# A change to a kernel

A Trainium2 kernel in raw Bass. Each change is traced through the code before it is run; then its result is given, and at the end why.

## The inputs

The reference program's inputs, by name, type and shape:

~~~text
x: float32 [6250, 128]
src: int32 [206250]
dst: int32 [206250]
edge_attr_128: float32 [206250, 128]
edge_attr_4: float32 [206250, 4]
edge_attr_8: float32 [206250, 8]
L0_gnn_W_l: float32 [128, 128]
L0_gnn_b_l: float32 [128]
L0_gnn_W_r: float32 [128, 128]
L0_gnn_b_r: float32 [128]
L0_gnn_W_e: float32 [128, 128]
L0_gnn_att: float32 [8, 16]
L0_gnn_b_att: float32 [128]
L0_gnn_W1: float32 [128, 512]
L0_gnn_b1: float32 [512]
L0_gnn_W2: float32 [512, 128]
L0_gnn_b2: float32 [128]
L0_gnn_g1: float32 [128]
L0_gnn_be1: float32 [128]
L0_gnn_g2: float32 [128]
L0_gnn_be2: float32 [128]
L1_gnn_W1_0e: float32 [32, 64]
L1_gnn_W1_1o: float32 [32, 64]
L1_gnn_W_mlp1: float32 [8, 64]
L1_gnn_W_mlp2: float32 [64, 64]
L1_gnn_Wp_00: float32 [64, 32]
L1_gnn_Wp_01: float32 [64, 32]
L1_gnn_Wp_10: float32 [64, 32]
L1_gnn_Wp_11: float32 [64, 32]
L1_gnn_W2_0e: float32 [64, 32]
L1_gnn_W2_1o: float32 [64, 32]
~~~

## The kernel

This version passes the check below. Parts that the changes do not touch are left out, as marked.

~~~python
import numpy as np
from contextlib import ExitStack
import concourse.bass as bass
from concourse import mybir
F32 = mybir.dt.float32
BF16 = mybir.dt.bfloat16
I32 = mybir.dt.int32
ALU = mybir.AluOpType
ACT = mybir.ActivationFunctionType
P = 128
N, E, D, H = 6250, 206250, 128, 8
O = D // H
OX = O + 1
FF = 4 * D
FC = FF // P
MUL, RADIAL, HID = 32, 8, 64
V3 = 3 * MUL
TG = 4
GE = TG * P
G = -(-E // GE)
T = G * TG
E_PAD = G * GE
LINES = max(n for n in range(1, P + 1) if T % n == 0)
TL = T // LINES
NB = 4
BATCHES = -(-(N + P) // (NB * P))
N_PAD = BATCHES * NB * P
BLOCKS = BATCHES * NB + 1
PARTS = 3
NARROW = P // PARTS
U = 8
PEEL = G % U + U
BIG = 1e30
LN_EPS = 1e-5
NODE_ROWS = ("b_att", "b2", "g1", "be1", "g2", "be2")
ERF_BOUND = 4.0
ERF_TOP = (-2.72614225801306e-10, 2.77068142495902e-08, -2.10102402082508e-06, -5.69250639462346e-05,
           -7.34990630326855e-04, -2.95459980854025e-03, -1.60960333262415e-02)
ERF_BOTTOM = (-1.45660718464996e-05, -2.13374055278905e-04, -1.68282697438203e-03, -7.37332916720468e-03, -1.42647390514189e-02)
ERF_LINKS = 5 + 6 + 5 + 3
MIX_C, MIX_S = float(np.cos(np.pi / 8)), float(np.sin(np.pi / 8))
SELF_SCALE = MIX_C / float(np.sqrt(MUL))
FEAT_SCALE = 1.0 / float(np.sqrt(MUL))
CONV_SCALE = MIX_S / float(np.sqrt(2 * MUL) * np.sqrt(32.0) * np.sqrt(2.0))
CONV_SCALE_B = CONV_SCALE / float(np.sqrt(3.0))
class Step:
    def __init__(self, at, i=0, stride=U, turns=False):
        self.at, self.i, self.stride, self.turns = at, i, stride, turns
    def back(self, n):
        return Step(self.at - n, self.i, self.stride, self.turns)
    def index(self, scale=1, plus=0):
        base = self.at * scale + plus
        return self.i * (self.stride * scale) + base if self.turns else base
    def uses(self, n=1, by=1):
        base = (self.at // n + 1) * by
        return self.i * (self.stride // n * by) + base if self.turns else base
    def slot(self, n):
        return self.at % n
def at_least(eng, sem, value):
    if not isinstance(value, int) or value > 0:
        eng.wait_ge(sem, value)
# ... lines 62 to 75 left out
def by_width(eng, narrow, run):
    flag = eng.value_load(narrow[0:1, 0:1], min_val=0, max_val=1)
    with eng.If(flag > 0):
        run(1)
    with eng.Else():
        run(TG)
B = 12
SPAN = 2 * B
FIRST = G % B if G % B else B
LAST = [8, 4]
SIZES = [FIRST] + [B] * ((G - FIRST) // B - 1) + LAST
WHERE = [(s, j) for s, n in enumerate(SIZES) for j in range(n)]
STEADY = B + 7
SHORT = G - sum(LAST)
def message_steps():
    at = []
    for g, (s, j) in enumerate(WHERE):
        soonest = g - j + SIZES[s] - 1 + 8
        if s == 0:
            at.append(soonest + j)
        elif g + STEADY < SHORT:
            at.append(g + STEADY)
        else:
            at.append(max(soonest, SHORT, at[-1] + (at[-2] == at[-1])))
    return at
MESSAGE_AT = message_steps()
LOOP_FROM, AFTER_LOOP = FIRST + 2 * SPAN - 1, sum(LAST) + 1
JOBS = (G - AFTER_LOOP - LOOP_FROM) // SPAN
JB = 3
JN = JB * P
JOB_READS = 3
SETTLED = LOOP_FROM + JOB_READS - (STEADY + 1)
UPD_FROM = JOBS * JB
UPD_BATCHES = -(-(-(-(N + 1) // P) - UPD_FROM) // NB)
FN = NB * P
FIN_JOBS = -(-N // FN)
FIN_EVERY = -(-E * FN // (N * GE))
FIN_AFTER = 3
SAME_SLOT = [sum(SIZES[s % 2:s + 1:2]) for s in range(len(SIZES))]
ROWS = H * B
EARLY = 13
LATER = 11
class Ring:
    def __init__(self, nc, ctx, q):
        self.q = q
        self.idx = ctx.enter_context(nc.sbuf_tensor("ring_idx", [P, 2, B * TG], I32))
        self.rows = ctx.enter_context(nc.sbuf_tensor("ring_rows", [P, SPAN, TG, D], F32))
        self.idx_loaded = [ctx.enter_context(nc.semaphore(f"ring_idx_loaded{b}")) for b in range(2)]
        self.gathered = [ctx.enter_context(nc.semaphore(f"ring_gathered{b}")) for b in range(SPAN)]
        self.pool_turn = ctx.enter_context(nc.semaphore("ring_pool_turn"))
        self.later_loaded = ctx.enter_context(nc.semaphore("ring_later_loaded"))
    def load(self, eng, s, first, n):
        eng.dma_start(self.idx[:, s.slot(2), 0:n * TG], self.q["src_tiles"][:, bass.ds(first.index(TG), n * TG)]).then_inc(self.idx_loaded[s.slot(2)], 16)
    def gather(self, pool, k):
        s, j, _ = place(k)
        b = k.slot(SPAN)
        if j == 0:
            pool.wait_ge(self.idx_loaded[s.slot(2)], s.uses(2, 16))
            pool.sem_inc(self.pool_turn, 1)
        for t in range(TG):
            pool.indirect_dma_start(self.rows[:, b, t, :], None, self.q["xl"][:, :],
                                    bass.IndirectOffsetOnAxis(ap=self.idx[:, s.slot(2), j * TG + t:j * TG + t + 1], axis=0)
                                    ).then_inc(self.gathered[b], 16)
AHEAD = 3
LENT = (FC + 4 * 2) * NB * P // (2 * D)
RADIAL_GROUPS = 4
class Ahead:
    def __init__(self, nc, ctx, sb, q, attn_acc):
        self.q = q
        self.resid = attn_acc[:, :, :, :].rearrange("p t h o -> p t (h o)")[:, :, 0:D]
        self.acc = ctx.enter_context(nc.sbuf_tensor("c_acc_conv", [P, BLOCKS, 2 * D], F32))
        self.edge4 = sb["xT"][:, 0:T * 4].rearrange("p (t c) -> p t c", c=4)
        self.idx = ctx.enter_context(nc.sbuf_tensor("ahead_idx", [P, T], I32))
        self.radial = ctx.enter_context(nc.sbuf_tensor("ahead_radial", [2 * RADIAL, 2, RADIAL_GROUPS, GE // 2], F32))
        self.rows = ctx.enter_context(nc.sbuf_tensor("ahead_rows", [P, U, TG, D], F32))
        self.idx_loaded = ctx.enter_context(nc.semaphore("ahead_idx_loaded"))
        self.radial_loaded = [ctx.enter_context(nc.semaphore(f"ahead_radial_loaded{b}")) for b in range(2)]
        self.rows_gathered = [ctx.enter_context(nc.semaphore(f"ahead_rows_gathered{b}")) for b in range(U)]
        self.pool_turn, self.edge4_loaded = ctx.enter_context(nc.semaphore("ahead_pool_turn")), ctx.enter_context(nc.semaphore("ahead_edge4_loaded"))
    def load_edge4(self, eng):
        eng.dma_start(self.edge4, self.q["edge4_tiles"].rearrange("p (t c) -> p t c", c=4)).then_inc(self.edge4_loaded, 16)
    def load_idx(self, eng):
        eng.dma_start(self.idx[:, :], self.q["src_tiles"][:, 0:T]).then_inc(self.idx_loaded, 16)
    def load_radial(self, eng, k):
        b = k.slot(2 * RADIAL_GROUPS) // RADIAL_GROUPS
        eng.dma_start(self.radial[:, b, :, :].rearrange("p g e -> p (g e)"),
                      self.q["radial_halves"][:, bass.ds(k.index(GE // 2), RADIAL_GROUPS * (GE // 2))]).then_inc(self.radial_loaded[b], 16)
    def gather(self, pool, k):
        for t in range(TG):
            pool.indirect_dma_start(self.rows[:, k.slot(U), t, :], None, self.q["feat"][:, :],
                                    bass.IndirectOffsetOnAxis(ap=self.idx[:, bass.ds(k.index(TG, t), 1)], axis=0)
                                    ).then_inc(self.rows_gathered[k.slot(U)], 16)
def place(g):
    s, j = WHERE[g.at]
    return Step(s, g.i, SPAN // B, g.turns), j, SIZES[s]
def lines_in_slot(s):
    base = 16 * SAME_SLOT[s.at]
    return s.i * (16 * B) + base if s.turns else base
def messages(k, later, live):
    if k.turns:
        return [k.back(STEADY + later)]
    return [Step(g, 0, k.stride) for g, at in enumerate(MESSAGE_AT) if at + later == k.at]
def closing(k, lag, live):
    if not live(lag):
        return None
    s, j, n = place(k.back(lag))
    return (s, n, k.back(lag)) if j == n - 1 else None
def bc(ap, axis, n):
    ap = ap.unsqueeze(axis)
    shape = list(ap.shape)
    shape[axis] = n
    return ap.broadcast_to(shape)
def set_up(nc, sb, q, out, acc, ring):
    with ExitStack() as ctx:
        def tile(name, shape, dt=F32):
            return ctx.enter_context(nc.sbuf_tensor("set_" + name, shape, dt))
        used = []
        def sem(name):
            used.append(ctx.enter_context(nc.semaphore("set_" + name)))
            return used[-1]
        BN = NB * P
        CHUNKS = [0, 1, 4, 7, 10, BATCHES]
        SLOTS = 4
        ROW_SLOTS = 5
        rows = tile("rows", [P, ROW_SLOTS, NB, D])
        parts = tile("parts", [P, SLOTS, NB, PARTS, D], BF16)
        proj = ctx.enter_context(nc.psum_tensor("set_proj", [P, 8, BN], F32))
# ... lines 203 to 208 left out
        CHECKS = JOBS + FIN_JOBS - 1
# ... lines 210 to 220 left out
        def nodes(table, n):
            return q[table][n * BN:(n + 1) * BN, :].rearrange("(t p) f -> p t f", p=P)
        ends = lines[:, 1:].rearrange("p (t e) -> p t e", e=P)
        def in_each(name):
            return q[name].rearrange("(a n) -> a n", a=1).partition_broadcast(P).rearrange("p a n -> p (a n)")
# ... lines 226 to 243 left out
            def _(sp):
                sp.dma_start(sb["W_l"][:, :], q["L0_gnn_W_l"]).then_inc(weights_loaded, 16)
                sp.dma_start(sb["b_l"][:, :], in_each("L0_gnn_b_l")).then_inc(weights_loaded, 16)
                for c, loaded in enumerate(x_loaded):
                    cols = slice(CHUNKS[c] * BN, CHUNKS[c + 1] * BN)
                    sp.dma_start(sb["xT"][:, cols], q["xT"][:, cols]).then_inc(loaded, 16)
                sp.dma_start(sb["W_r"][:, :], q["L0_gnn_W_r"]).then_inc(weights_loaded, 16)
                for n in range(BATCHES):
                    sp.wait_ge(rows_ready, n + 1)
                    sp.dma_start(nodes("xl", n), rows[:, n % ROW_SLOTS, :, :]).then_inc(xl_stored[n % ROW_SLOTS], 16)
                for b in range(ROW_SLOTS):
                    sp.wait_ge(xl_stored[b], 16 * len(range(b, BATCHES, ROW_SLOTS)))
            @block.tensor
            def _(pe):
                pe.wait_ge(weights_loaded, 48)
                for n in range(BATCHES):
                    if n in CHUNKS:
                        pe.wait_ge(x_loaded[CHUNKS.index(n)], 16)
                    at_least(pe, rows_ready, n - 7)
                    for t in range(NB):
                        last = nc.tensor.matmul(proj[:, n % 8, t * D:(t + 1) * D], sb["xT"][:, (n * NB + t) * P:(n * NB + t + 1) * P], sb["W_l"][:, :], start=True, stop=True)
                    last.then_inc(xl_projected, 1)
            @block.scalar
            def _(act):
                ring.load(act, Step(0), Step(0), SIZES[0])
                ring.load(act, Step(1), Step(SIZES[0]), SIZES[1])
# ... lines 270 to 298 left out
        with nc.Block() as block:
# ... lines 300 to 321 left out
            def _(pool):
                for k in range(EARLY):
                    ring.gather(pool, Step(k))
            @block.tensor
            def _(pe):
                for n in range(BATCHES):
                    at_least(pe, parts_ready, n - 7)
                    for t in range(NB):
                        last = nc.tensor.matmul(proj[:, n % 8, t * D:(t + 1) * D], sb["xT"][:, (n * NB + t) * P:(n * NB + t + 1) * P], sb["W_r"][:, :], start=True, stop=True)
                    last.then_inc(xr_projected, 1)
            @block.scalar
            def _(act):
                for n in range(BATCHES + 1):
                    if n < BATCHES:
                        act.wait_ge(xr_projected, n + 1)
                        at_least(act, parts_stored[n % SLOTS], n // SLOTS * 16)
                        nc.scalar.activation(parts[:, n % SLOTS, :, 0, :], proj[:, n % 8, :].rearrange("p (t f) -> p t f", f=D), ACT.Copy).then_inc(high_ready, 1)
                    if n:
                        g = n - 1
                        act.wait_ge(rest_ready, g + 1)
                        nc.scalar.activation(parts[:, g % SLOTS, :, 1, :], proj[:, g % 8, :].rearrange("p (t f) -> p t f", f=D), ACT.Copy).then_inc(mid_ready, 1)
            @block.vector
            def _(dve):
# ... lines 345 to 381 left out
                dve.tensor_scalar(base_all[:, :], base_all[:, :], P - 1, None, ALU.bitwise_and).then_inc(chain, 1)
                dve.reduce_max(widest[:, :], span[:, :], mybir.AxisListType.X).then_inc(chain, 1)
                dve.tensor_scalar(sb["tile_block"][:, :], sb["tile_base"][:, :], P.bit_length() - 1, None, ALU.arith_shift_right)
                dve.wait_ge(chain, 9)
# ... lines 386 to 393 left out
                def by_block(ap):
                    return ap.rearrange("p (s j) -> p s j", j=B)
# ... lines 396 to 403 left out
def attention(nc, sb, q, out, acc, ring):
    with ExitStack() as ctx:
        def tile(name, shape, dt=F32):
            return ctx.enter_context(nc.sbuf_tensor("attn_" + name, shape, dt))
        def bank(name, shape):
            return ctx.enter_context(nc.psum_tensor("attn_" + name, shape, F32))
        def sem(name):
            return ctx.enter_context(nc.semaphore("attn_" + name))
        U = SPAN
        NX = U
        ND = 4
        HX = H * OX
        ENDS, CHAIN, DROPS, FACTORS = TG * ROWS, TG * ROWS + 2 * B, TG * ROWS + 4 * B, TG * ROWS + 4 * B + H
# ... lines 417 to 451 left out
        MS = 13
        max_turns = sem("max_turns")
        T_ENDS, T_CHAIN, T_EXP = 1, 2, 3
        MT = 3
        TAIL = MESSAGE_AT[-1] + 2 - (G - 1)
        PEEL = LOOP_FROM
        END = AFTER_LOOP
# ... lines 459 to 468 left out
        def one_slot(g):
            return g.turns or LOOP_FROM - STEADY - 2 <= g.at < G - AFTER_LOOP - STEADY - 1
        def sums_slot(g):
            return 0 if one_slot(g) else g.slot(2)
        IN_LOOP, AFTER = sums_ps[:, 1, 0:JN], pre_ps[:, 0, 0:JN]
        def by_rows(work):
            return work.rearrange("p (t f) -> p t f", f=D)
# ... lines 476 to 480 left out
        PS = 5
        ROOT = ["spread", "halved", "guess"] + [f"{part}{n}" for n in range(3) for part in ("square", "error", "better")]
        DVE_LINKS = (["den", "inv", "y", "y_x", "y_b", "h_stats", "h_moments"] + ["h_" + link for link in ROOT] + ["h", "turned_h", "h_g1", "h_be1", "h_b2", "v", "v_stats", "v_moments"]
                     + ["v_" + link for link in ROOT] + ["v_norm", "v_g2", "v_x", "v_be2", "x2_stats", "x2_moments"] + ["x2_" + link for link in ROOT] + ["x2", "turned_x2", "feat", "self"])
        AT = {link: n + 1 for n, link in enumerate(DVE_LINKS)}
        DS = len(DVE_LINKS)
        U_Y, U_H, U_HT, U_HIDDEN, U_FFN, U_V, U_VN, U_VE, U_X, U_XT, U_FEAT, U_SELF, U_STORE, U_LOAD = 3, 5, 6, 7, 11, 12, 13, 14, 15, 16, 17, 19, 22, 23
        def node_row(name):
            return bc(sb["node_rows"][:, NODE_ROWS.index(name) * D:(NODE_ROWS.index(name) + 1) * D], 1, JB)
        def job_of(k):
            return Step(0, k.i, 1, True)
        def job_nodes(table, job):
            return q[table][bass.ds(job.index(JN), JN), :].rearrange("(t p) f -> p t f", p=P)
        def job_acc(job):
            return acc[:, bass.ds(job.index(JB), JB), :, :]
        def load_x(sp, job):
            sp.dma_start(x_rows[:, :, :], job_nodes("x_pad", job)).then_inc(x_loaded, 16)
        def job_on_sp(sp, job, u):
            if u == U_STORE:
                sp.wait_ge(job_dve, job.index(DS, AT["feat"]))
                sp.dma_start(job_nodes("feat", job), feat[:, :, :]).then_inc(feat_stored, 16)
            if u == U_LOAD:
                sp.wait_ge(feat_stored, job.uses(1, 16))
                load_x(sp, job.back(-1))
        def hidden_chunk(pe, work, at, c, moving):
            nc.tensor.matmul(work, sb["W1"][:, c * P:(c + 1) * P], moving, start=True, stop=True).then_inc(hidden_ready, 1)
# ... lines 507 to 536 left out
        def job_on_act(act, work, done, u):
            if U_HIDDEN <= u < U_HIDDEN + FC:
                c = u - U_HIDDEN
                act.wait_ge(hidden_ready, done.index(FC, c + 1))
                nc.scalar.activation(hidden[:, c, :], work, ACT.Gelu, bias=sb["b1"][:, c:c + 1]).then_inc(gelu_ready, 1)
        def gelu_on_dve(dve, work, done, c, at):
            u, y, square, top_of, bottom = leaky[:, 0, 0:JN], leaky[:, 1, 0:JN], fifth[:, 0, 0:JN], fifth[:, 1, 0:JN], far[:, 0:JB, :].rearrange("p t e -> p (t e)")
            links = 0
            def after():
                dve.wait_ge(erf_links, at.index(FC * ERF_LINKS, c * ERF_LINKS + links))
# ... lines 547 to 549 left out
            after()
            nc.vector.tensor_scalar(y, u, float(np.sqrt(0.5)), ERF_BOUND, ALU.mult, ALU.min).then_inc(erf_links, 1)
            links += 1
            after()
# ... lines 554 to 586 left out
        def job_on_dve(dve, work, job, settled, u):
            def after(link):
                dve.wait_ge(job_dve, job.index(DS, AT[link]))
            def measure(of):
                for t in range(JB):
                    last = nc.vector.bn_stats(stats[:, t, :], of[:, t, :])
                last.then_inc(job_dve, 1)
            def aggregate():
                dve.sem_inc(aggregate_turn, 1)
                for t in range(JB):
                    last = nc.vector.bn_aggr(moments[:, t, :], stats[:, t, :])
                last.then_inc(job_dve, 1)
# ... lines 599 to 614 left out
            def normalise(of):
                for t in range(JB):
                    last = nc.vector.tensor_scalar(of[:, t, :], of[:, t, :], moments[:, t, 0:1], rstd[:, t:t + 1], ALU.subtract, ALU.mult)
                last.then_inc(job_dve, 1)
            if u == U_Y:
# ... lines 620 to 624 left out
                nc.vector.tensor_tensor(h[:, :, :].rearrange("p t (h o) -> p (t h) o", o=O), job_acc(job)[:, :, :, 0:O].rearrange("p t h o -> p (t h) o"),
                                        bc(den[:, :, :].rearrange("p t h -> p (t h)"), 2, O), ALU.mult).then_inc(job_dve, 1)
                dve.wait_ge(x_loaded, job.uses(1, 16))
                after("y")
# ... lines 629 to 689 left out
        def _(sp):
            def run(wins):
                rows = NARROW * PARTS if wins == 1 else P
                rel_line = q["rel_group"] if wins == 1 else q["rel_tile"]
                def body(k, live):
# ... lines 695 to 698 left out
                    sp.dma_start(rel[0:rows, b, :], rel_line[bass.ds(k.index(GE), GE)].rearrange("(a n) -> a n", a=1)
                                 .partition_broadcast(rows).rearrange("p a n -> p (a n)")).then_inc(rel_loaded[b], 16)
                    sp.dma_start(attrT[:, b, :], q["attrT"][:, bass.ds(k.index(GE), GE)]).then_inc(attr_xr_loaded[b], 16)
                    for w in range(wins):
                        base = sp.value_load(sb["tile_base"][0:1, bass.ds(k.index(TG, w), 1)], min_val=0, max_val=N)
                        if wins == 1:
                            sp.dma_start(xr_win[0:rows, b, 0, 0, :], q["xr_parts"][bass.ds(base, NARROW), :].rearrange("n (c f) -> (n c) f", c=PARTS)).then_inc(attr_xr_loaded[b], 16)
                        else:
                            sp.dma_start(xr_win[:, b, w, :, :], q["xr_parts"][bass.ds(base, rows), :].rearrange("n (c f) -> n c f", c=PARTS)).then_inc(attr_xr_loaded[b], 16)
                    s, j, n = place(k)
                    if j == 0:
# ... lines 710 to 730 left out
        def _(pool):
            def body(k, live):
                if not live(0) or (not k.turns and k.at < EARLY):
                    return
                if k.turns or k.at >= NX:
                    pool.wait_ge(msg_ready, k.back(NX).uses())
                    pool.sem_inc(ring.pool_turn, 1)
                ring.gather(pool, k)
            steps(pool, G, PEEL, U, 0, body, END, True)
        @block.tensor
        def _(pe):
            ident = sb["ident"]
            pe.wait_ge(zeroed, 6)
            def run(wins):
                def body(k, live):
# ... lines 746 to 787 left out
                    if closing(k, 5, live):
# ... lines 789 to 791 left out
                        nc.tensor.matmul(to[:, 0, 0:n], heads_of[:, 0:n * H], left[:, s.slot(2), B - n:B], start=True, stop=True)
                        nc.tensor.matmul(to[:, 1, 0:n], heads_of[:, 0:n * H], right[:, B - n + 1:B + 1], start=True, stop=True).then_inc(max_turns, 1)
                    if closing(k, 7, live):
                        s, n, _ = closing(k, 7, live)
# ... lines 796 to 818 left out
        def _(act):
            def body(k, live):
# ... lines 821 to 833 left out
                for g in messages(k, 0, live):
                    at_least(act, onehot_ready, g.back(1).uses())
                    for t in range(TG):
                        nc.scalar.activation(far[:, t, :], sb["iota"][:, :], ACT.Abs, bias=sb["dst_pos"][:, bass.ds(g.index(TG, t), 1)], scale=-1.0).then_inc(far_ready, 1)
                    act.wait_ge(far_ready, g.uses(1, TG))
                    at_least(act, sums_ready, g.back(2).uses())
# ... lines 840 to 846 left out
        def _(dve):
            ident = sb["ident"]
            dve.memset(att_pad[:, :], 0.0).then_inc(zeroed, 1)
            nc.vector.reduce_sum(head_of[:, :], ident[0:ROWS, 0:ROWS].rearrange("p (j h) -> p h j", h=H), mybir.AxisListType.X).then_inc(zeroed, 1)
            nc.vector.reduce_sum(group_of[:, :], ident[0:ROWS, 0:ROWS].rearrange("p (j h) -> p j h", h=H), mybir.AxisListType.X).then_inc(zeroed, 1)
            dve.tensor_copy(heads_of[:, :].rearrange("p (j h) -> p j h", h=H), bc(ident[0:H, 0:H], 1, B)).then_inc(zeroed, 1)
            dve.memset(right[:, :], -BIG).then_inc(zeroed, 1)
            dve.wait_ge(zeroed, 1)
# ... lines 855 to 857 left out
            def run(wins):
                rows, row = (NARROW * PARTS, sb["window_row"]) if wins == 1 else (P, sb["row"])
                def body(k, live):
# ... lines 861 to 864 left out
                    for n in messages(k, 2 if wins == 1 else 1, live):
# ... lines 866 to 869 left out
                        if j == 0:
                            old = acc[:, bass.ds(block_of[0], 1), :, :].rearrange("p b h o -> p (b h) o")
                            nc.vector.tensor_tensor(old, old, bc(turn_ps[:, s.slot(2), FACTORS:FACTORS + H], 2, OX), ALU.mult).then_inc(factored, 1)
                            dve.wait_ge(factored, s.uses())
                        dve.wait_ge(sums_ready, n.uses())
# ... lines 875 to 882 left out
                    if closing(k, 7, live):
                        s, n, g = closing(k, 7, live)
                        R, b = n * H, s.slot(2)
                        dve.wait_ge(max_steps, s.index(MS, M_TOP))
                        nc.vector.tensor_scalar(drop[:, :], left[:, b, B - n:B - n + 1], top[0:H, 0:1], 0.0, ALU.subtract, ALU.min).then_inc(max_steps, 1)
                        dve.wait_ge(max_steps, s.index(MS, M_DROP))
                        nc.vector.tensor_tensor(top[0:R, :], logit_ps[0:R, b, :], top[0:R, :], ALU.subtract).then_inc(max_steps, 1)
                        nc.vector.tensor_scalar(drop_row[:, :], sb["iota"][0:H, :], sb["first_pos"][:, bass.ds(g.back(n - 1).index(), 1)], drop[:, :],
                                                ALU.is_equal, ALU.mult).then_inc(max_steps, 1)
                    if closing(k, 6, live):
# ... lines 893 to 895 left out
                        chain = turn_ps[0:R, b, CHAIN:CHAIN + 2 * B].rearrange("p (a j) -> p a j", a=2)[:, :, 0:n]
                        nc.vector.tensor_tensor(picked[0:R, :, 0:n], chain, bc(group_of[0:R, 0:n], 1, 2), ALU.mult).then_inc(max_steps, 1)
                        dve.wait_ge(max_steps, s.index(MS, M_PICKED))
                        nc.vector.reduce_sum(carry[0:R, :], picked[0:R, :, 0:n], mybir.AxisListType.X).then_inc(max_steps, 1)
                        dve.wait_ge(max_steps, s.index(MS, M_CARRY))
                        nc.vector.tensor_tensor_scan(turn_ps[0:R, b, :], limit[0:R, b, 0:GE], logit_ps[0:R, b, :],
                                                     carry[0:R, 0:1], ALU.min, ALU.max).then_inc(max_steps, 1)
                        dve.wait_ge(max_steps, s.index(MS, M_CARRIED))
                        nc.vector.tensor_tensor_scan(top[0:R, ::-1], limit[0:R, b, GE:0:-1], turn_ps[0:R, b, ::-1],
                                                     carry[0:R, 1:2], ALU.min, ALU.max).then_inc(max_steps, 1)
                    if closing(k, 5, live):
                        s, n, g = closing(k, 5, live)
# ... lines 908 to 912 left out
                        nc.vector.tensor_tensor_scan(left[:, b, B - n + 1:B + 1], sb["csel"][:, bass.ds(first.index(), n)], at_ends[:, 1, :],
                                                     before, ALU.min, ALU.max).then_inc(max_steps, 1)
                        nc.vector.tensor_tensor_scan(right[:, B - n:B][:, ::-1], sb["dsel"][:, bass.ds(first.index(), n)], at_ends[:, 0, ::-1],
                                                     -BIG, ALU.min, ALU.max).then_inc(max_steps, 1)
                    if closing(k, 4, live):
                        s, n, g = closing(k, 4, live)
# ... lines 919 to 922 left out
                        nc.vector.tensor_tensor_scan(turn_ps[0:R, b, :], limit[0:R, b, 0:GE], logit_ps[0:R, b, :],
                                                     -BIG, ALU.min, ALU.max).then_inc(max_steps, 1)
                        dve.wait_ge(max_steps, s.index(MS, M_PREFIX))
                        at_least(dve, max_turns, s.index(MT))
                        nc.vector.tensor_tensor_scan(top[0:R, ::-1], limit[0:R, b, GE:0:-1], turn_ps[0:R, b, ::-1],
                                                     -BIG, ALU.min, ALU.max).then_inc(max_steps, 1)
                        dve.wait_ge(max_steps, s.index(MS, M_LOCAL))
                        nc.vector.tensor_tensor(ends[0:R, :, 0:n], bc(group_of[0:R, 0:n], 1, 2), bc(top[0:R, 0:GE:GE - 1], 2, n), ALU.mult).then_inc(max_steps, 1)
                    for g in messages(k, 0, live):
                        s, j, _ = place(g)
# ... lines 933 to 938 left out
                        nc.vector.tensor_tensor(to[:, :, :, 0:O], xl_rows[:, g.slot(NX), :, :].rearrange("p t (h o) -> p t h o", o=O),
                                                bc(weights, 3, O), ALU.mult).then_inc(msg_ready, 1)
                    if live(1):
                        z = k.back(1)
# ... lines 943 to 955 left out
def update_nodes(nc, sb, q, out, acc, done_with, ahead):
    with ExitStack() as ctx:
        def tile(name, shape, dt=F32):
            return ctx.enter_context(nc.sbuf_tensor("upd_" + name, shape, dt))
        def bank(name, shape):
            return ctx.enter_context(nc.psum_tensor("upd_" + name, shape, F32))
        def sem(name):
            return ctx.enter_context(nc.semaphore("upd_" + name))
        BN = NB * P
# ... lines 965 to 988 left out
        H_LINKS, V_LINKS = 4, 8
        def node_row(name):
            return sb["node_rows"][:, NODE_ROWS.index(name) * D:(NODE_ROWS.index(name) + 1) * D]
        V_SUMMED, V_X_ADDED = 1, 6
        aggregate_turn = sem("aggregate_turn")
        class Norm:
            def __init__(self, name):
                self.stats, self.moments = tile(name + "_stats", [P, NB, 6]), tile(name + "_moments", [P, NB, 2])
                self.spread, self.rstd = tile(name + "_spread", [P, NB]), tile(name + "_rstd", [P, NB])
                self.spread_ready, self.rstd_ready = sem(name + "_spread_ready"), sem(name + "_rstd_ready")
        norm_h, norm_v, norm_x2 = Norm("norm_h"), Norm("norm_v"), Norm("norm_x2")
        LAGS = 5
        UN = 4
        PN = UPD_BATCHES
        block = ctx.enter_context(nc.Block())
        def nodes(table, k):
            return q[table][bass.ds(k.index(BN, UPD_FROM * P), BN), :].rearrange("(t p) f -> p t f", p=P)
# ... lines 1006 to 1026 left out
        def _(pool):
            nc.gpsimd.tensor_tensor(shift[:, :], node_row("be1"), node_row("b2"), ALU.add).then_inc(shift_ready, 1)
            pool.wait_ge(shift_ready, 1)
            def invert(norm, g):
                pool.wait_ge(norm.spread_ready, g.uses())
                nc.gpsimd.tensor_tensor(norm.rstd[:, :], norm.spread[:, :], sb["minus_half"][:, :], ALU.pow).then_inc(norm.rstd_ready, 1)
            def body(k, live):
# ... lines 1034 to 1037 left out
                if live(1):
# ... lines 1039 to 1041 left out
                    to = h_bias[:, g.slot(2), :, :]
                    nc.gpsimd.tensor_tensor(to, h[:, g.slot(2), :, :], bc(node_row("g1"), 1, NB), ALU.mult).then_inc(h_scaled, 1)
                    pool.wait_ge(h_scaled, g.uses())
                    nc.gpsimd.tensor_tensor(to, to, bc(shift[:, :], 1, NB), ALU.add).then_inc(h_bias_ready, 1)
                if live(0):
                    rows = x_rows[:, k.slot(4), :, :]
                    pool.wait_ge(x_loaded[k.slot(4)], k.uses(4, 16))
                    at_least(pool, h_ready, k.back(2).uses())
                    nc.gpsimd.tensor_tensor(x_bias[:, k.slot(2), :, :], rows, bc(node_row("b_att"), 1, NB), ALU.add).then_inc(x_bias_ready, 1)
                    pool.wait_ge(x_bias_ready, k.uses())
                    nc.gpsimd.tensor_tensor(rows, rows, bc(node_row("be2"), 1, NB), ALU.add).then_inc(x_be2_ready, 1)
                if live(3):
                    invert(norm_x2, k.back(3))
# ... lines 1055 to 1101 left out
        def _(act):
            def body(k, live):
# ... lines 1104 to 1109 left out
                if live(3):
                    g = k.back(3)
                    act.wait_ge(x2_turned, g.uses())
                    at_least(act, table_ready, g.back(1).uses())
                    nc.scalar.activation(x2T[:, :], x2T_ps[:, :], ACT.Copy).then_inc(x2T_ready, 1)
                if live(0):
                    act.wait_ge(h_turned, k.uses())
                    at_least(act, hidden_ready, k.index(FC))
                    nc.scalar.activation(hT[:, :], hT_ps[:, :], ACT.Identity, scale=sb["norm_columns"][:, 0:1], bias=sb["norm_columns"][:, 1:2]).then_inc(hT_ready, 1)
                if live(3):
                    g = k.back(3)
                    act.wait_ge(table_ready, g.uses())
                    at_least(act, feat_stored[g.slot(2)], g.back(2).uses(2, 16))
                    nc.scalar.activation(feat[:, g.slot(2), :, :], table_ps[:, :, 0:D], ACT.Copy, scale=FEAT_SCALE).then_inc(feat_ready, 1)
            steps(act, UPD_BATCHES, PN, UN, LAGS, body)
        @block.vector
        def _(dve):
            class Chain:
                def __init__(self, links, start):
                    self.links, self.start, self.made = links, start, 0
                def link(self, ins):
                    ins.then_inc(self.links, 1)
                    self.made += 1
                def wait(self):
                    at_least(dve, self.links, self.start + self.made if self.made else self.start)
            def measure(chain, norm, of):
                chain.wait()
                for t in range(NB):
                    last = nc.vector.bn_stats(norm.stats[:, t, :], of[:, t, :])
                chain.link(last)
            def aggregate(chain, norm):
                chain.wait()
                dve.sem_inc(aggregate_turn, 1)
                for t in range(NB):
                    last = nc.vector.bn_aggr(norm.moments[:, t, :], norm.stats[:, t, :])
                chain.link(last)
            def spread(chain, norm):
                chain.wait()
                nc.vector.tensor_scalar(norm.spread[:, :], norm.moments[:, :, 1], LN_EPS, None, ALU.add).then_inc(norm.spread_ready, 1)
            def normalise(norm, to, of, g):
                dve.wait_ge(norm.rstd_ready, g.uses())
                for t in range(NB):
                    last = nc.vector.tensor_scalar(to[:, t, :], of[:, t, :], norm.moments[:, t, 0:1], norm.rstd[:, t:t + 1], ALU.subtract, ALU.mult)
                return last
# ... lines 1154 to 1217 left out
                    aggregate(vs, norm_x2)
                    spread(vs, norm_x2)
            steps(dve, UPD_BATCHES, PN, UN, LAGS, body)
def convolution(nc, sb, q, out, ahead):
    with ExitStack() as ctx:
        def tile(name, shape, dt=F32):
            return ctx.enter_context(nc.sbuf_tensor("conv_" + name, shape, dt))
        def bank(name, shape):
            return ctx.enter_context(nc.psum_tensor("conv_" + name, shape, F32))
        def sem(name):
            return ctx.enter_context(nc.semaphore("conv_" + name))
        NX = 8
        ND = 2 * RADIAL_GROUPS
        HE = GE // 2
        DX = 2 * D
        acc, rows, radial, edge4 = ahead.acc, ahead.rows, ahead.radial, ahead.edge4
        idx_loaded, radial_loaded, rows_gathered, edge4_loaded = ahead.idx_loaded, ahead.radial_loaded, ahead.rows_gathered, ahead.edge4_loaded
        onehot = tile("onehot", [P, 2, TG, P])
        hid1 = tile("hid1", [2 * HID, 2, HE])
        hid2 = tile("hid2", [2 * HID, 2, HE])
        scaled = tile("scaled", [P, 2, TG, 2 * MUL])
        dots = sb["W1"][:, 0:TG * V3].rearrange("p (t c w) -> p t c w", t=TG, c=3)
        dot = tile("dot", [P, 2, TG, MUL])
        scal = tile("scal", [P, TG, MUL])
        vals = tile("vals", [P, 2, TG, DX])
        hid1_ps = bank("hid1_ps", [2 * HID, GE])
        hid2_ps = bank("hid2_ps", [2 * HID, GE])
        w_ps = bank("w_ps", [P, 2, TG, D])
        sums_ps = bank("sums_ps", [P, 2, GE])
        zeroed = sem("zeroed")
        onehot_ready, hid1_ready, gelu1_ready, hid2_ready, gelu2_ready = sem("onehot_ready"), sem("hid1_ready"), sem("gelu1_ready"), sem("hid2_ready"), sem("gelu2_ready")
        w_ready, scaled_ready, products, vals_ready = sem("w_ready"), sem("scaled_ready"), sem("products"), sem("vals_ready")
        sums_ready, acc_steps = sem("sums_ready"), sem("acc_steps")
        TAIL = 5
        PRODUCTS = 5
        resid = ahead.resid
        turn_ps = bank("turn_ps", [P, NB, P])
        out_ps = bank("out_ps", [P, NB, D])
        turned = [sb["W2"][:, :, :], sb["node_rows"][:, 0:NB * P].rearrange("p (t n) -> p t n", t=NB)]
        stats, moments = tile("stats", [P, NB, 6]), tile("moments", [P, NB, 2])
        spread, rstd, error = tile("spread", [P, NB]), tile("rstd", [P, NB]), tile("error", [P, NB])
        fin_pe, fin_dve, aggregate_turn, done_ready, stored = sem("fin_pe"), sem("fin_dve"), sem("aggregate_turn"), sem("done_ready"), sem("stored")
        PE_TURN0, PE_TURN1, PE_OUT = range(1, 4)
        FPS = 3
        FIN_LINKS = (["turned0", "turned1", "v", "stats", "moments", "spread", "halved", "guess"]
                     + [f"{part}{n}" for n in range(3) for part in ("square", "error", "better")])
        FAT = {link: n + 1 for n, link in enumerate(FIN_LINKS)}
        FDS = len(FIN_LINKS)
        def fin_tiles(j):
            return range(j * NB, min((j + 1) * NB, -(-N // P)))
        def fin_settled(j):
            return G if j == FIN_JOBS - 1 else (j + 1) * FIN_EVERY + FIN_AFTER
        def fin_pieces(step):
            found = []
            for j in range(FIN_JOBS - 1):
                u = step - fin_settled(j) - TAIL
                if fin_settled(j) + TAIL + 7 <= G + TAIL:
                    found += [(j, u // 2, None)] if u in (0, 2, 4) else []
                    found += [(j, None, {1: 0, 3: 1, 5: 2, 6: 3}[u])] if u in (1, 3, 5, 6) else []
                elif 0 <= u < 4:
                    found.append((j, u if u < 3 else None, u))
            return found
# ... lines 1280 to 1296 left out
            def after(link):
                dve.wait_ge(fin_dve, j * FDS + FAT[link])
# ... lines 1299 to 1337 left out
            def body(k, live):
                if not live(0) or k.at % RADIAL_GROUPS or (not k.turns and k.at < ND):
                    return
                sp.wait_ge(hid1_ready, k.back(RADIAL_GROUPS + 1).uses())
                ahead.load_radial(sp, k)
# ... lines 1343 to 1353 left out
        def _(pool):
            def body(k, live):
                if not live(0) or (not k.turns and k.at < AHEAD):
                    return
                if k.turns or k.at >= NX:
                    pool.wait_ge(vals_ready, k.back(NX).uses())
                    pool.sem_inc(ahead.pool_turn, 1)
                ahead.gather(pool, k)
            steps(pool, G, PEEL, U, 0, body, written_out=True)
        @block.tensor
        def _(pe):
            def run(wins):
                def body(k, live):
                    if live(4):
                        g = k.back(4)
                        pe.wait_ge(vals_ready, g.uses())
                        pe.wait_ge(onehot_ready, g.uses())
                        at_least(pe, acc_steps, g.back(2 if wins == 1 else 1).uses(1, 2 * wins))
# ... lines 1372 to 1382 left out
                    if live(1):
                        g = k.back(1)
                        pe.wait_ge(gelu1_ready, g.uses())
                        at_least(pe, gelu2_ready, g.back(1).uses())
                        nc.tensor.matmul(hid2_ps[:, 0:HE], sb["mlp2"][:, :], hid1[:, g.slot(2), :], start=True, stop=True).then_inc(hid2_ready, 1)
                    if live(0):
                        pe.wait_ge(radial_loaded[k.slot(ND) // RADIAL_GROUPS], k.uses(ND, 16))
                        at_least(pe, gelu1_ready, k.back(1).uses())
                        nc.tensor.matmul(hid1_ps[:, 0:HE], sb["mlp1"][:, :], radial[:, k.slot(ND) // RADIAL_GROUPS, k.slot(RADIAL_GROUPS), :], start=True, stop=True).then_inc(hid1_ready, 1)
                    if wins == 1:
                        for j, piece, _ in fin_pieces(k.index()):
                            if piece is not None:
                                fin_on_pe(pe, j, piece, 2 * fin_settled(j))
                steps(pe, G, PEEL, U, TAIL, body, written_out=wins == 1)
                for j in range(FIN_JOBS - 1 if wins == 1 else 0, FIN_JOBS):
                    for piece in range(3):
                        fin_on_pe(pe, j, piece, 2 * wins * G)
            by_width(pe, sb["narrow"], run)
        @block.scalar
        def _(act):
            act.wait_ge(edge4_loaded, 16)
            def body(k, live):
                if live(2):
                    g = k.back(2)
                    act.wait_ge(w_ready, g.uses())
                    at_least(act, vals_ready, g.back(2).uses())
                    for t in range(TG):
                        nc.scalar.activation(scaled[:, g.slot(2), t, :], w_ps[:, g.slot(2), t, 0:2 * MUL], ACT.Copy,
                                             scale=edge4[:, bass.ds(g.index(TG, t), 1), 0:1].rearrange("p t c -> p (t c)")).then_inc(scaled_ready, 1)
                if live(1):
                    g = k.back(1)
                    act.wait_ge(hid2_ready, g.uses())
                    at_least(act, w_ready, g.back(2).uses())
                    nc.scalar.activation(hid2[:, g.slot(2), :], hid2_ps[:, 0:HE], ACT.Gelu_apprx_tanh, scale=1.0 / float(np.sqrt(HID))).then_inc(gelu2_ready, 1)
                if live(0):
                    act.wait_ge(hid1_ready, k.uses())
                    at_least(act, hid2_ready, k.back(2).uses())
                    nc.scalar.activation(hid1[:, k.slot(2), :], hid1_ps[:, 0:HE], ACT.Gelu_apprx_tanh, scale=1.0 / float(np.sqrt(RADIAL))).then_inc(gelu1_ready, 1)
            steps(act, G, PEEL, U, TAIL, body, written_out=True)
        @block.vector
        def _(dve):
# ... lines 1424 to 1426 left out
            def run(wins):
                def body(k, live):
# ... lines 1429 to 1443 left out
                                dve.wait_ge(sums_ready, g.uses())
                            at_least(dve, acc_steps, first + 2 * w if w else first)
                            nc.vector.scalar_tensor_tensor(out=here, in0=sums, scalar=sb["keep"][:, tile_at], in1=here,
                                                           op0=ALU.mult, op1=ALU.add).then_inc(acc_steps, 1)
                            nc.vector.scalar_tensor_tensor(out=beyond, in0=sums, scalar=sb["pass_on"][:, tile_at], in1=beyond,
                                                           op0=ALU.mult, op1=ALU.add).then_inc(acc_steps, 1)
                    if live(3):
                        g = k.back(3)
                        s = g.slot(2)
                        r = rows[:, g.slot(NX), :, :]
                        e0 = r[:, :, 0:MUL]
                        e1 = r[:, :, MUL:D].rearrange("p t (c w) -> p t c w", c=3)
                        a1 = bc(edge4[:, bass.ds(g.index(TG), TG), 1:4], 3, MUL)
                        to, w = vals[:, s, :, :], w_ps[:, s, :, :]
                        at_least(dve, vals_ready, g.back(1).uses())
                        dve.wait_ge(rows_gathered[g.slot(NX)], g.uses(NX, 16 * TG))
                        nc.vector.tensor_tensor(dots[:, :, :, :], e1, a1, ALU.mult).then_inc(products, 1)
                        dve.wait_ge(scaled_ready, g.uses(1, TG))
                        nc.vector.tensor_tensor(scal[:, :, :], w[:, :, 2 * MUL:3 * MUL], e0, ALU.mult).then_inc(products, 1)
                        dve.wait_ge(products, g.index(PRODUCTS, 1))
                        nc.vector.tensor_tensor(dot[:, 0, :, :], dots[:, :, 0, :], dots[:, :, 1, :], ALU.add).then_inc(products, 1)
                        nc.vector.tensor_tensor(to[:, :, 0:MUL], scaled[:, s, :, 0:MUL], e0, ALU.mult)
                        dve.wait_ge(products, g.index(PRODUCTS, 3))
                        nc.vector.tensor_tensor(dot[:, 1, :, :], dot[:, 0, :, :], dots[:, :, 2, :], ALU.add).then_inc(products, 1)
                        nc.vector.tensor_tensor(to[:, :, MUL:D].rearrange("p t (c w) -> p t c w", c=3), e1, bc(scaled[:, s, :, MUL:2 * MUL], 2, 3), ALU.mult)
                        nc.vector.tensor_tensor(to[:, :, D:D + V3].rearrange("p t (c w) -> p t c w", c=3), bc(scal[:, :, :], 2, 3), a1, ALU.mult).then_inc(products, 1)
                        dve.wait_ge(products, g.index(PRODUCTS, 4))
                        nc.vector.tensor_tensor(to[:, :, D + V3:DX], dot[:, 1, :, :], w[:, :, 3 * MUL:4 * MUL], ALU.mult).then_inc(vals_ready, 1)
                    if wins == 1:
                        for j, _, piece in fin_pieces(k.index()):
                            if piece is not None:
                                fin_on_dve(dve, j, piece)
                steps(dve, G, PEEL, U, TAIL, body, written_out=wins == 1)
                for j in range(FIN_JOBS - 1 if wins == 1 else 0, FIN_JOBS):
                    for piece in range(4):
                        fin_on_dve(dve, j, piece)
            by_width(dve, sb["narrow"], run)
def program(nc, q, out):
    with ExitStack() as ctx:
        def tile(name, shape, dt=F32):
            return ctx.enter_context(nc.sbuf_tensor(name, shape, dt))
# ... lines 1485 to 1495 left out
        with nc.sbuf_tensor("c_acc_attn", [P, BLOCKS, H, OX], F32) as acc:
# ... lines 1497 to 1524 left out
def kernel(**inputs):
# ... lines 1526 to 1528 left out
    def padded(x, n, value=0):
        return np.concatenate([x, np.full((n - x.shape[0],) + x.shape[1:], value, x.dtype)])
# ... lines 1531 to 1554 left out
    q = {k: nc.dram_tensor("in_" + k, v.shape, mybir.dt.from_np(v.dtype), kind="ExternalInput").ap() for k, v in arrays.items()}
    for name, shape in (("xl", (N_PAD, D)), ("feat", ((UPD_FROM + UPD_BATCHES * NB) * P, D)), ("limit", (E_PAD + 1,))):
        q[name] = nc.dram_tensor(name, shape, F32).ap()
    for name, shape in (("xr_parts", (N_PAD, PARTS * D)), ("rel_group", (E_PAD,)), ("rel_tile", (E_PAD,))):
        q[name] = nc.dram_tensor(name, shape, BF16).ap()
    out = nc.dram_tensor("out", (N, D), F32, kind="ExternalOutput").ap()
# ... lines 1561 to 1563 left out
~~~

## The check

Each version is built for the chip and then run in the instruction-level simulator with its race detector on. The run must end, and the outputs must be finite and agree with the reference within bounds. A version can fail by a data race, a semaphore race, a deadlock, NaN or inf, wrong values, a read of memory that it has not written, or a refusal by the build. The simulator fills memory that was never written with NaN and refuses most reads of bytes that still belong to an earlier tile. The race detector takes semaphore waits and drains, with what follows from them, as order. Queue order serves between TensorE's matmuls and transposes, except in the row-tile case below; on another engine it does not order a compute instruction's write after an earlier compute instruction's read, whatever the distance. It also counts as data races, when nothing orders them, two engines on one PSUM bank and 32-partition quadrant, reads included; two matmuls from different row tiles of one tiling mode into one bank and quadrant; and two Pool instructions in which different Q7 cores both read or both write the same 16 partitions, the cores being counted from each operand's start partition. A wait on an engine's compute instruction covers its earlier compute instructions. Most reads of SBUF or PSUM bytes last written under another tensor's name are refused, padding included.

## Change 1, to the kernel above

~~~diff
--- before.py
+++ after.py
@@ -1227,6 +1227,7 @@
         def sem(name):
             return ctx.enter_context(nc.semaphore("conv_" + name))
         NX = 8
+        EDGE_GROUPS = 4
         ND = 2 * RADIAL_GROUPS
         HE = GE // 2
         DX = 2 * D
@@ -1235,12 +1236,11 @@
         onehot = tile("onehot", [P, 2, TG, P])
         hid1 = tile("hid1", [2 * HID, 2, HE])
         hid2 = tile("hid2", [2 * HID, 2, HE])
-        scaled = tile("scaled", [P, 2, TG, 2 * MUL])
         dots = sb["W1"][:, 0:TG * V3].rearrange("p (t c w) -> p t c w", t=TG, c=3)
-        dot = tile("dot", [P, 2, TG, MUL])
-        scal = tile("scal", [P, TG, MUL])
+        dot = tile("dot", [P, TG, MUL])
         vals = tile("vals", [P, 2, TG, DX])
         hid1_ps = bank("hid1_ps", [2 * HID, GE])
+        edge_ps = hid1_ps[:, HE:HE + 2 * EDGE_GROUPS * TG * 3].rearrange("p (b g t c) -> p b g t c", b=2, t=TG, c=3)
         hid2_ps = bank("hid2_ps", [2 * HID, GE])
         w_ps = bank("w_ps", [P, 2, TG, D])
         sums_ps = bank("sums_ps", [P, 2, GE])
@@ -1249,7 +1249,7 @@
         w_ready, scaled_ready, products, vals_ready = sem("w_ready"), sem("scaled_ready"), sem("products"), sem("vals_ready")
         sums_ready, acc_steps = sem("sums_ready"), sem("acc_steps")
         TAIL = 5
-        PRODUCTS = 5
+        PRODUCTS = 4
         resid = ahead.resid
         turn_ps = bank("turn_ps", [P, NB, P])
         out_ps = bank("out_ps", [P, NB, D])
@@ -1405,9 +1405,13 @@
                 if live(2):
                     g = k.back(2)
                     act.wait_ge(w_ready, g.uses())
-                    at_least(act, vals_ready, g.back(2).uses())
+                    if g.at % EDGE_GROUPS == 0:
+                        n = min(EDGE_GROUPS, G - g.index())
+                        nc.scalar.activation(edge_ps[:, g.slot(2 * EDGE_GROUPS) // EDGE_GROUPS, 0:n, :, :].rearrange("p g t c -> p (g t) c"),
+                                             edge4[:, bass.ds(g.index(TG), n * TG), 1:4], ACT.Copy)
                     for t in range(TG):
-                        nc.scalar.activation(scaled[:, g.slot(2), t, :], w_ps[:, g.slot(2), t, 0:2 * MUL], ACT.Copy,
+                        scaled = w_ps[:, g.slot(2), t, 0:2 * MUL]
+                        nc.scalar.activation(scaled, scaled, ACT.Copy,
                                              scale=edge4[:, bass.ds(g.index(TG, t), 1), 0:1].rearrange("p t c -> p (t c)")).then_inc(scaled_ready, 1)
                 if live(1):
                     g = k.back(1)
@@ -1453,22 +1457,22 @@
                         r = rows[:, g.slot(NX), :, :]
                         e0 = r[:, :, 0:MUL]
                         e1 = r[:, :, MUL:D].rearrange("p t (c w) -> p t c w", c=3)
-                        a1 = bc(edge4[:, bass.ds(g.index(TG), TG), 1:4], 3, MUL)
+                        a1 = bc(edge_ps[:, g.slot(2 * EDGE_GROUPS) // EDGE_GROUPS, g.slot(EDGE_GROUPS), :, :], 3, MUL)
                         to, w = vals[:, s, :, :], w_ps[:, s, :, :]
+                        scal = w[:, :, 2 * MUL:3 * MUL]
                         at_least(dve, vals_ready, g.back(1).uses())
+                        dve.wait_ge(scaled_ready, g.uses(1, TG))
                         dve.wait_ge(rows_gathered[g.slot(NX)], g.uses(NX, 16 * TG))
                         nc.vector.tensor_tensor(dots[:, :, :, :], e1, a1, ALU.mult).then_inc(products, 1)
-                        dve.wait_ge(scaled_ready, g.uses(1, TG))
-                        nc.vector.tensor_tensor(scal[:, :, :], w[:, :, 2 * MUL:3 * MUL], e0, ALU.mult).then_inc(products, 1)
+                        nc.vector.tensor_tensor(scal, scal, e0, ALU.mult).then_inc(products, 1)
+                        nc.vector.tensor_tensor(to[:, :, 0:MUL], w[:, :, 0:MUL], e0, ALU.mult)
                         dve.wait_ge(products, g.index(PRODUCTS, 1))
-                        nc.vector.tensor_tensor(dot[:, 0, :, :], dots[:, :, 0, :], dots[:, :, 1, :], ALU.add).then_inc(products, 1)
-                        nc.vector.tensor_tensor(to[:, :, 0:MUL], scaled[:, s, :, 0:MUL], e0, ALU.mult)
+                        nc.vector.reduce_sum(dot[:, :, :], dots[:, :, :, :].rearrange("p t c w -> p t w c"), mybir.AxisListType.X).then_inc(products, 1)
+                        nc.vector.tensor_tensor(to[:, :, MUL:D].rearrange("p t (c w) -> p t c w", c=3), e1, bc(w[:, :, MUL:2 * MUL], 2, 3), ALU.mult)
+                        dve.wait_ge(products, g.index(PRODUCTS, 2))
+                        nc.vector.tensor_tensor(to[:, :, D:D + V3].rearrange("p t (c w) -> p t c w", c=3), bc(scal, 2, 3), bc(edge4[:, bass.ds(g.index(TG), TG), 1:4], 3, MUL), ALU.mult).then_inc(products, 1)
                         dve.wait_ge(products, g.index(PRODUCTS, 3))
-                        nc.vector.tensor_tensor(dot[:, 1, :, :], dot[:, 0, :, :], dots[:, :, 2, :], ALU.add).then_inc(products, 1)
-                        nc.vector.tensor_tensor(to[:, :, MUL:D].rearrange("p t (c w) -> p t c w", c=3), e1, bc(scaled[:, s, :, MUL:2 * MUL], 2, 3), ALU.mult)
-                        nc.vector.tensor_tensor(to[:, :, D:D + V3].rearrange("p t (c w) -> p t c w", c=3), bc(scal[:, :, :], 2, 3), a1, ALU.mult).then_inc(products, 1)
-                        dve.wait_ge(products, g.index(PRODUCTS, 4))
-                        nc.vector.tensor_tensor(to[:, :, D + V3:DX], dot[:, 1, :, :], w[:, :, 3 * MUL:4 * MUL], ALU.mult).then_inc(vals_ready, 1)
+                        nc.vector.tensor_tensor(to[:, :, D + V3:DX], dot[:, :, :], w[:, :, 3 * MUL:4 * MUL], ALU.mult).then_inc(vals_ready, 1)
                     if wins == 1:
                         for j, _, piece in fin_pieces(k.index()):
                             if piece is not None:
~~~

### Trace

1. The hunks, in order.
- Adds `EDGE_GROUPS = 4`.
- Removes SBUF tiles `scaled` and `scal`; `dot` becomes `[P, TG, MUL]`; adds `edge_ps`, a view of `hid1_ps` from column `HE`.
- `PRODUCTS` goes from 5 to 4 (semaphore `products`).
- ScalarE: drops `at_least(act, vals_ready, g.back(2).uses())`; adds a copy of `edge4[..., 1:4]` into `edge_ps` when `g.at % 4 == 0`; scales `w_ps[:, slot, t, 0:64]` in place.
- VectorE: `a1` now reads `edge_ps`; `scal` is in place in `w_ps` columns 64:96; the `scaled_ready` wait moves up; `reduce_sum` replaces two adds; the `products` waits are renumbered.

2. Where does `edge_ps` lie? GE = 512, HE = 256, `2 * HID` = 128. `hid1_ps` is `[128, 512]` fp32, 2048 bytes per partition. The view spans 2·4·4·3 = 96 columns, 256 to 351, bytes 1024 to 1407. The matmul writes `hid1_ps[:, 0:HE]`, bytes 0 to 1023. PSUM holds hid1 1 bank, hid2 1, `w_ps` 2, `sums_ps` 2, `turn_ps` 1 and `out_ps` 1: all 8 banks, every tensor a multiple of 2 KiB. So `hid1_ps` is exactly one bank, and `edge_ps` shares it with the hidden pre-activations on all four quadrants. The Trainium skill, PSUM — Partial Sum Buffer, states that two different engines on one bank and quadrant collide even on disjoint columns and even when both only read. The check counts this as a data race. The bank now has three users: TensorE, ScalarE and VectorE.

3. Is VectorE's read of `a1` ordered against ScalarE's Gelu read of `hid1_ps[:, 0:HE]`? At step k, ScalarE issues the scaling of group k−2 (`scaled_ready`), the hid2 Gelu of k−1, then `activation(hid1[...], hid1_ps[:, 0:HE], ...)` for group k. VectorE at step g+3 waits:
- `vals_ready` ≥ g, its own counter;
- `scaled_ready` ≥ 4(g+1);
- `rows_gathered`, from Pool.

For g = 0 the wait `scaled_ready` ≥ 4 is met in ScalarE's step 2. It covers ScalarE's earlier instructions, the Gelus of groups 0 and 1. The Gelu of group 2 comes after those increments, in the same step, so VectorE's first `dots` multiply is not ordered after it. In the other direction, that Gelu waits on `hid1_ready` ≥ 3 and `hid2_ready` ≥ 1, both from TensorE at steps 2 and 1. TensorE's printed waits on VectorE, `vals_ready` ≥ g+1 for `g = k.back(4)` among them, are not live before step 4. Nothing at TensorE's step 2 can follow group 0's `dots`, which itself needs the scaling of w(0). The gather for groups below AHEAD = 3 is issued before this phase and carries no ScalarE order. Finding: ScalarE's read (group 2) and VectorE's read (group 0) of one bank and quadrant are unordered.

4. TensorE against VectorE on that bank. At step 3 TensorE writes `hid1_ps[:, 0:HE]` after `radial_loaded` and `gelu1_ready` ≥ 3. Neither follows VectorE. `live(4)` is not yet true. The w matmuls (lines 1372 to 1382) are left out. A wait there for `w_ps` slot reuse cannot be seen, and step 3's pair does not depend on it. In a middle trip, g = 200: VectorE reads after `scaled_ready` ≥ 804, while ScalarE's Gelu of group 202 follows that increment. Its TensorE dependency reaches `vals_ready` ≥ 199 (group 198) at TensorE's step 202, short of group 200. The conflict recurs on every trip until hid1 work ends. G = ceil(206250/512) = 403, so groups 401 and 402 have no Gelu of group g+2 left to meet.

5. ScalarE's new write against TensorE. At step 2 (g = 0) ScalarE waits `w_ready` ≥ 1, then writes `edge_ps[:, 0, 0:4]`. TensorE's body puts the w matmul before the `live(0)` matmul, so hid1(2) is issued after w(0). Besides `radial_loaded` it waits only on `gelu1_ready` ≥ 2, the Gelu of group 1 from ScalarE's step 1, which precedes the copy. The copy does not wait for `hid1_ready` ≥ 3. A TensorE write and a ScalarE write on one bank are therefore unordered. This pair arises even earlier than the pair in step 3, subject to where the omitted lines place the w matmul.

6. Who writes `edge_ps` before it is read? Group 0 writes half 0 for groups 0 to 3, group 4 writes half 1, group 8 writes half 0 again. The scalings after the copy increment `scaled_ready`, and a wait on them covers the earlier copy, so the read of written bytes is ordered. Last block: g = 400, n = min(4, 3) = 3, half `0 // 4` = 0; tiles 1600 to 1611 with T = 1612 are in range, and groups 400 to 402 read entries 0 to 2. The bytes carry the name `hid1_ps`. Reuse of half 0 at group 8 needs group 3's read finished; `w_ready` ≥ 9 follows TensorE's step-10 wait on `vals_ready` ≥ 7, which covers it. `G - g.index()` needs an integer; the call uses `written_out=True`, and `steps` is left out.

7. The dropped `vals_ready` wait guarded the SBUF `scaled` slot. The in-place write follows `w_ready`, so slot reuse rests on the w matmul's own wait, in the omitted lines. Each `w_ps` slot is 4·128·4 = 2048 bytes, one bank. VectorE touches slot s only after all four scalings, so ScalarE and VectorE are separated there.

8. `products` with PRODUCTS = 4: the increments are dots (1), scal (2), reduce (3), the `D:D + V3` product (4). For g = 0 the waits are 1 before the reduce, 2 before reading `scal`, 3 before reading `dot`; for g = 1 they are 5, 6, 7. Each wait names the right producer. The wait on `vals_ready` ≥ g orders the rewrite of `dots` and `dot` after the previous group's reads. The in-place `scal` write (columns 64:96) and the neighbouring read (0:32) are disjoint and on one engine.

9. Operands. Each `tensor_tensor` has at most one PSUM input: `a1` with SBUF `e1`, `scal` with SBUF `e0`, `bc(scal)` with SBUF `edge4`, SBUF `dot` with `w`. All PSUM writes are fp32. The reduce sums over c after `"p t c w -> p t w c"`, the same sum as the two adds. SBUF use shrinks. No refusal shows in the printed lines.

10. Weighing. Values, counts and bounds hold. The shared `hid1_ps` bank gives unordered pairs from group 0 onward: ScalarE's copy against TensorE's hid1(2) write, and VectorE's `a1` read against ScalarE's Gelu of group 2. The second pair rests only on printed lines and holds on every schedule. The forecast is a data race, reported as a PSUM bank conflict at the start of the convolution.

Verdict before the run: it fails with a data race (chance of passing: 4 in 100).

### Result

The version failed with a data race.

~~~text
PsumBankConflict: PSUM bank conflict (core 0): Activation WRITE(conv_hid1_ps) and the earlier PE WRITE(conv_hid1_ps) both use PSUM bank 0, partitions 0-31, and nothing orders them: the earlier instruction is PE instruction #5280 and engine Activation is only synchronized with PE instructions through #5278.
Prior Instruction I-72825 :  PE Matmult wait:S[conv_gelu1_ready]>=2 out=[dt.float32@conv_hid1_ps_set:[[512, 128], [1, 256]]] in=[dt.float32@ahead_radial_set+512:[[2048, 16], [1, 256]], dt.float32@c_mlp1_set:[[128, 16], [1, 128]]] start_tensor_calc=True stop_tensor_calc=True tile_size=(32, 128) tile_position=(0, 0)  update:S[conv_hid1_ready]++1
Current Instruction I-80534 : ACT Activation wait:S[conv_w_ready]>=1 out=[dt.float32@conv_hid1_ps_set+256:[[512, 128], [1, 48]]] in=[dt.float32@c_xT_set+1:[[6656, 128], [4, 16], [1, 3]], 0, 1, 0] func=ActivationFunctionType.Copy 
~~~

## Trying a fix

Step 5 of the trace found this fault. The message's Activation WRITE, 48 elements at offset 256 after `w_ready` ≥ 1, is group 0's `edge_ps` copy; its PE WRITE, waiting `gelu1_ready` ≥ 2, is hid1(2), #5280. The copy's order reaches only #5278. A bank without TensorE, plus ordered copies, cures it.

~~~diff
--- before.py
+++ after.py
@@ -1241,6 +1241,7 @@
         vals = tile("vals", [P, 2, TG, DX])
         hid1_ps = bank("hid1_ps", [2 * HID, GE])
-        edge_ps = hid1_ps[:, HE:HE + 2 * EDGE_GROUPS * TG * 3].rearrange("p (b g t c) -> p b g t c", b=2, t=TG, c=3)
-        hid2_ps = bank("hid2_ps", [2 * HID, GE])
+        hid2_ps = hid1_ps[:, HE:GE]
+        edge_bank = bank("edge_ps", [P, GE])
+        edge_ps = edge_bank[:, 0:2 * EDGE_GROUPS * TG * 3].rearrange("p (b g t c) -> p b g t c", b=2, t=TG, c=3)
         w_ps = bank("w_ps", [P, 2, TG, D])
         sums_ps = bank("sums_ps", [P, 2, GE])
@@ -1389,4 +1390,5 @@
                         pe.wait_ge(radial_loaded[k.slot(ND) // RADIAL_GROUPS], k.uses(ND, 16))
                         at_least(pe, gelu1_ready, k.back(1).uses())
+                        at_least(pe, hid2_ready, k.back(1).uses())
                         nc.tensor.matmul(hid1_ps[:, 0:HE], sb["mlp1"][:, :], radial[:, k.slot(ND) // RADIAL_GROUPS, k.slot(RADIAL_GROUPS), :], start=True, stop=True).then_inc(hid1_ready, 1)
                     if wins == 1:
@@ -1408,4 +1410,5 @@
                     if g.at % EDGE_GROUPS == 0:
                         n = min(EDGE_GROUPS, G - g.index())
+                        at_least(act, vals_ready, g.back(1).uses())
                         nc.scalar.activation(edge_ps[:, g.slot(2 * EDGE_GROUPS) // EDGE_GROUPS, 0:n, :, :].rearrange("p g t c -> p (g t) c"),
                                              edge4[:, bass.ds(g.index(TG), n * TG), 1:4], ACT.Copy)
@@ -1417,4 +1420,6 @@
                     g = k.back(1)
                     act.wait_ge(hid2_ready, g.uses())
+                    if live(0):
+                        act.wait_ge(hid1_ready, k.uses())
                     at_least(act, w_ready, g.back(2).uses())
                     nc.scalar.activation(hid2[:, g.slot(2), :], hid2_ps[:, 0:HE], ACT.Gelu_apprx_tanh, scale=1.0 / float(np.sqrt(HID))).then_inc(gelu2_ready, 1)
~~~

Both hidden halves share one bank: ScalarE's two Gelus of step k follow hid2(k−1) and hid1(k), and the next hid2 waits for them. TensorE's own wait orders its two row tilings. `edge_ps` takes the freed bank, so the total stays eight; each copy waits for the previous group's `vals_ready`, while `scaled_ready` orders the reads. The waits point backwards, so deadlock looks unlikely. The main risk is the omitted `w_ps` reuse wait or another hidden race. Chance of passing: 83 in 100.

The patched version passed the check.

The pass bears out the cause, and the patch cures it: in-place scaling and a PSUM `a1` stay. It was not run on a chip. The hidden matmuls and Gelus lose their separate banks, so hid1(k) and the Gelu of hid2(k−1) may no longer overlap. `vals_ready` orders each copy behind the whole previous group, where its `dots` would do. No hunk was run alone; the added `hid2_ready` wait may be more order than needed.

## Why change 1 failed

The rule is in the check and in the Trainium skill, PSUM — Partial Sum Buffer: the accesses of two engines must be ordered per bank and quadrant, even on disjoint columns. Before the change the bank's only printed users were the hid1 matmul and its Gelu, ordered by `hid1_ready` one way and `gelu1_ready` the other. By the same page, a chip whose two accesses overlap raises a collision error and mostly drops the ScalarE write; not run on a chip.

The trace in hindsight. Step 5 decided it, on the shared bank established in step 2. Its doubt over the left-out w matmul lines is settled by the message: the wait falls short of the hid1 matmul.

Step 3's pair, on which step 10 rested most, was not reported; the run stopped at the earlier pair, and the patched version takes the Gelus out of the edge bank. Step 6 weighed only the reuse of a half. By bank, group 4's copy also meets VectorE's read for group 3: behind `w_ready` ≥ 5, the printed TensorE wait reaches only `vals_ready` ≥ 3, which is group 2. The patch's `vals_ready` wait orders that pair.

Step 6's doubt over `G - g.index()` is settled by the build. Step 7's dropped `vals_ready` wait on the scaling and step 8's `products` lines stand unchanged in the patched version, which passed; the wait that the patch adds runs only where a copy is made. The slot reuse that step 7 left to the omitted lines is also served by a printed wait: if the left-out lines issue w(g) at TensorE's step g + 2, the `live(4)` block ahead of it has already waited for the `vals_ready` of group g − 2.

To carry over. When a change borrows spare columns of a PSUM tensor, work out which bank they lie in and list every engine that touches it; the accesses of any two engines to that bank and quadrant need an order, from semaphore waits or drains and what follows from them, disjoint columns and reads included.
